# A change to a kernel

A Trainium2 kernel in Tile. Each change is traced through the code before it is run; then its result is given, and at the end why.

## The inputs

From the reference program:

~~~python
kernel_name = 'mk_decoder_postln_d1_seqx_r4_4fc5f6'
~~~

The reference program's inputs, by name, type and shape:

~~~text
x: float32 [2, 512, 1024]
ctx_4096: float32 [2, 1024, 1024]
L0_attn_wq: float32 [4096, 1024]
L0_attn_wk: float32 [1024, 1024]
L0_attn_wv: float32 [1024, 1024]
L0_attn_wo: float32 [1024, 4096]
L0_xattn_x1_scale: float32 [1]
L0_xattn_x1_zp: float32 [1]
L0_xattn_x2_scale: float32 [1]
L0_xattn_x2_zp: float32 [1]
L0_ffn_w_gate: float32 [2752, 1024]
L0_ffn_w_up: float32 [2752, 1024]
L0_ffn_w_down: float32 [1024, 2752]
~~~

## The kernel

This version passes the check below. Parts that the changes do not touch are left out, as marked.

~~~python
from contextlib import ExitStack
import concourse.bass as bass
import concourse.tile as tile
from concourse import mybir
from concourse.bass import ts
from concourse.masks import make_identity
from concourse._compat import with_exitstack
F32 = mybir.dt.float32
BF16 = mybir.dt.bfloat16
I32 = mybir.dt.int32
F32R = mybir.dt.float32r
AF = mybir.ActivationFunctionType
ALU = mybir.AluOpType
AX = mybir.AxisListType
PSUM = bass.MemoryType.PSUM
P = 128
B = 2
N = 512
NT = B * N
D = 1024
KC = D // P
NTT = NT // P
TPB = N // P
NQ = 32
NKV = 8
G = NQ // NKV
M = 1024
INTER = 2752
NCHUNK = INTER // P
REST = INTER - NCHUNK * P
# ... lines 31 to 36 stand in the diff
QMID = 128.0
MASKED = -3.0e38
def inverse_root(nc, pool, ve):
    sd = pool.tile([P, 1], F32, tag="ln_sd", name="ln_sd")
    nc.scalar.activation(sd, ve, AF.Sqrt)
    r0 = pool.tile([P, 1], F32, tag="ln_r0", name="ln_r0")
    nc.vector.reciprocal(r0, sd)
    c = pool.tile([P, 1], F32, tag="ln_c", name="ln_c")
    nc.vector.scalar_tensor_tensor(c, r0, r0, ve, ALU.mult, ALU.mult)
    nc.vector.tensor_scalar(c, c, -0.5, 1.5, ALU.mult, ALU.add)
    r = pool.tile([P, 1], F32, tag="ln_r", name="ln_r")
    nc.vector.tensor_tensor(r, r0, c, ALU.mult)
    return r
def layer_norm(nc, pool, x):
    stats = pool.tile([P, 2, 6], F32, tag="ln_stats", name="ln_stats")
    for h in range(2):
        nc.vector.bn_stats(stats[:, h, :], x[:, ts(h, HALF)])
# ... lines 54 to 56 left out
    nc.vector.tensor_scalar(ve, mv[:, 1:2], LN_EPS, None, ALU.add)
    r = inverse_root(nc, pool, ve)
    nc.vector.tensor_scalar(x, x, mv[:, 0:1], r, ALU.subtract, ALU.mult)
def strassen_right(nc, pool, x, name):
    b11, b12, b21, b22 = (x[:, ts(k, KH), ts(n, NH)] for k in range(2) for n in range(2))
    t = pool.tile([P, 3, KH, NH], F32, tag="t", name=name)
    t1, t2, t4 = (t[:, k] for k in range(3))
    nc.vector.tensor_tensor(t1, b12, b11, ALU.subtract)
    nc.vector.tensor_tensor(t2, b22, t1, ALU.subtract)
    nc.vector.tensor_tensor(b12, b22, b12, ALU.subtract)
    nc.vector.tensor_tensor(t4, b21, t2, ALU.subtract)
    return b11, b21, b22, t4, t1, t2, b12
def strassen_left(nc, pool, w, name):
    a11, a12, a21, a22 = (w[:, h, ts(k, KH)] for h in range(2) for k in range(2))
    s = pool.tile([P, 3, KH, P], F32, tag="s", name=name)
    s1, s2, s4 = (s[:, k] for k in range(3))
    nc.vector.tensor_tensor(s1, a21, a22, ALU.add)
    nc.vector.tensor_tensor(s2, s1, a11, ALU.subtract)
    nc.vector.tensor_tensor(a21, a11, a21, ALU.subtract)
    nc.vector.tensor_tensor(s4, a12, s2, ALU.subtract)
    return a11, a12, s4, a22, s1, s2, a21
def strassen(nc, psum, work, left, right, outs, name):
    c11, c12, c21, c22 = outs
    def product(ps, k, start):
        for c in range(KH):
            nc.tensor.matmul(ps, left[k - 1][:, c, :], right[k - 1][:, c, :],
                             start=start and c == 0, stop=c == KH - 1, skip_group_check=True)
    one, two = (psum.tile([P, NH], F32, tag="p", name=f"prod{h}_{name}") for h in range(2))
    p1, u2, u3 = (work.tile([P, NH], F32, tag=f"st{k}", name=f"st{k}_{name}", bufs=1) for k in range(3))
    product(one, 1, True)
    nc.scalar.copy(p1, one)
    yield
    product(two, 6, True)
    nc.vector.tensor_tensor(u2, two, p1, ALU.add)
    yield
    product(one, 2, False)
    nc.scalar.copy(c11, one)
    yield
    product(two, 7, False)
    nc.vector.tensor_tensor(u3, two, p1, ALU.add)
    yield
    three = psum.tile([P, NH], F32, tag="p", name=f"prod2_{name}")
    product(three, 5, True)
    nc.vector.tensor_tensor(c22, three, u3, ALU.add)
    yield
    product(two, 4, False)
    nc.vector.tensor_tensor(c21, two, p1, ALU.add)
    yield
    product(three, 3, False)
    nc.vector.tensor_tensor(c12, three, u2, ALU.add)
    yield
# ... lines 108 to 128 stand in the diff
        kvpool = ctx.enter_context(tc.tile_pool(name="a_kv", bufs=2))
        work = ctx.enter_context(tc.tile_pool(name="a_work", bufs=2))
# ... lines 131 to 142 stand in the diff
            _, g, j = order[n]
            w = wpool.tile([P, 2, KC, P], F32, tag="w", name=f"w_{n}")
            for h in range(2):
                src = (wv_d if h else wk_d)[g] if j == 0 else wq_d[g * G + 2 * (j - 1) + h]
                nc.sync.dma_start(out=w[:, h], in_=src)
            weights[n] = w
# ... lines 149 to 177 stand in the diff
            for c in range(KC):
                for h in range(2):
                    nc.tensor.matmul(ps[h], weights[0][:, h, c], x0[:, c], start=c == 0, stop=c == KC - 1)
            for h in range(2):
                nc.scalar.copy(outs[h], ps[h])
            load_weight(2)
            prepare(1)
            right[0] = strassen_right(nc, tpool, x0, "t_0")
        def project(n):
            b, g, j = order[n]
            if j == 0:
                c1 = kT[b, g] = kvpool.tile([P, N], F32, tag="kT", name=f"kT_{n}")
                c2 = vT[b, g] = kvpool.tile([P, N], F32, tag="vT", name=f"vT_{n}", bufs=1)
            else:
                c1, c2 = (qpool.tile([P, N], F32, tag="qT", name=f"qT_{n}_{h}") for h in range(2))
                qT[b, g, 2 * j - 2], qT[b, g, 2 * j - 1] = c1, c2
            if n == 0:
                project_first((c1, c2))
                yield
                return
            outs = c1[:, :NH], c1[:, NH:], c2[:, :NH], c2[:, NH:]
            for k, _ in enumerate(strassen(nc, ps_p, work, lefts.pop(n), right[b], outs, n)):
                if k == 0:
                    prepare(n + 1)
                elif k == 5:
                    load_weight(n + 2)
                yield
        def transpose_v(b, g):
            ps = ps_t.tile([P, TPB, P], F32, tag="t", name=f"vtr_{b}_{g}")
            for i in range(TPB):
                nc.tensor.transpose(ps[:, i, :], vT[b, g][:, ts(i, P)], ident)
            v[b, g] = kvpool.tile([P, TPB, P], F32, tag="v", name=f"v_{b}_{g}")
            nc.scalar.copy(v[b, g], ps)
# ... lines 211 to 217 left out
        def scores(b, g, i):
# ... lines 219 to 222 left out
            for h in range(G):
                nc.tensor.matmul(
                    ps[:, h, :width], qT[b, g, h][:, ts(i, P)], kT[b, g][:, lo : lo + width],
# ... lines 226 to 231 left out
            nc.vector.copy_predicated(
                s, mask_i.unsqueeze(1).to_broadcast([P, G, P]), ps[:, :, width - P : width]
            )
            top = work.tile([P, G], F32, tag="top", name=f"top_{b}_{g}_{i}")
            nc.vector.tensor_reduce(top, s, AX.X, ALU.max)
            nc.vector.tensor_scalar(top, top, -QSCALE, None, ALU.mult)
            total = work.tile([P, G], F32, tag="total", name=f"total_{b}_{g}_{i}")
            for h in range(G):
# ... lines 240 to 243 left out
            inv = work.tile([P, G], F32, tag="inv", name=f"inv_{b}_{g}_{i}")
            nc.vector.reciprocal(inv, total)
            nc.vector.tensor_tensor(s, s, inv.unsqueeze(2).to_broadcast([P, G, P]), ALU.mult)
            return s
        def transpose_p(b, g, i, s):
            ps = ps_t.tile([P, G, P], F32, tag="t", name=f"pt_{b}_{g}_{i}")
            for h in range(G):
                nc.tensor.transpose(ps[:, h, :], s[:, h, :], ident)
            cur = work.tile([P, G, P], F32, tag="cur", name=f"cur_{b}_{g}_{i}", bufs=1)
            if i == 0:
                nc.vector.tensor_copy(cur, ps)
                return cur, None
            prev = work.tile([P, G, P], F32, tag="prev", name=f"prev_{b}_{g}_{i}", bufs=1)
# ... lines 257 to 302 stand in the diff
        for k in range(4):
            nc.sync.dma_start(out=par[:, k : k + 1], in_=sc_d[k].partition_broadcast(P))
        self.inv = inv = one.tile([P, 4], F32, tag="inv", name="inv")
        nc.vector.reciprocal(inv[:, 0:1], par[:, 0:1])
        nc.vector.reciprocal(inv[:, 2:3], par[:, 2:3])
        self.s12 = one.tile([P, 1], F32, tag="s12", name="s12")
        nc.vector.tensor_tensor(self.s12, par[:, 0:1], par[:, 2:3], ALU.mult)
        self.c12 = c12 = one.tile([P, 2], F32, tag="c12", name="c12")
        for k in range(2):
            nc.vector.tensor_scalar(c12[:, k : k + 1], par[:, 2 * k + 1 : 2 * k + 2], -1.0, QMID, ALU.mult, ALU.add)
        self.kcc = one.tile([P, 1], F32, tag="kcc", name="kcc")
        nc.vector.scalar_tensor_tensor(self.kcc, c12[:, 0:1], float(M), c12[:, 1:2], ALU.mult, ALU.mult)
        self.down = one.tile([P, 1], F32, tag="down", name="down")
        nc.vector.memset(self.down, -(RND + QMID))
        self.a2, self.base = {}, {}
    def quantise(self, src, k, tmp, out, total=None):
        nc, inv, par = self.nc, self.inv, self.par
        nc.vector.tensor_scalar(tmp, src, inv[:, 2 * k : 2 * k + 1], par[:, 2 * k + 1 : 2 * k + 2], ALU.mult, ALU.add)
        nc.vector.tensor_scalar(tmp, tmp, 0.0, 255.0, ALU.max, ALU.min)
        nc.vector.tensor_scalar(tmp, tmp, RND, None, ALU.add)
        nc.scalar.activation(out, tmp, AF.Identity, bias=self.down, accum_out=total)
    def context(self, b):
        nc = self.nc
        one, raw, work, ps_p = self.pools
        a2 = self.a2[b] = []
        for c in range(KC):
            r = raw.tile([P, D], F32, tag="raw", name=f"raw_{b}_{c}")
            nc.sync.dma_start(out=r, in_=self.ctx_d[b, ts(c, P), :])
            a = one.tile([P, D], BF16, tag=f"a2_{c}", name=f"a2_{b}_{c}")
            self.quantise(r, 1, r, a)
            a2.append(a)
            yield
        base = self.base[b] = one.tile([P, D], F32, tag="base", name=f"base_{b}")
        for e in range(2):
            ps = ps_p.tile([P, HALF], F32, tag="p", name=f"cs_{b}_{e}")
            for c in range(KC):
# ... lines 339 to 348 stand in the diff
            tmp = raw.tile([P, D], F32, tag="raw", name=f"tmp_{t}")
            a1 = work.tile([P, D], BF16, tag="a1", name=f"a1_{t}", bufs=1)
            rows = work.tile([P, 1], F32, tag="rows", name=f"rows_{t}")
            self.quantise(x, 0, tmp, a1, rows)
            nc.vector.tensor_tensor(rows, rows, self.c12[:, 1:2], ALU.mult)
            yield
            a1T = work.tile([P, KC, P], BF16, tag="a1T", name=f"a1T_{t}", bufs=1)
            ps = ps_p.tile([P, KC, P], BF16, tag="p", name=f"q_{t}")
            for c in range(KC):
                nc.tensor.transpose(ps[:, c, :], a1[:, ts(c, P)], self.ident_bf)
            nc.scalar.copy(a1T, ps)
            yield
            for e in range(2):
                half = ts(e, HALF)
                ps = ps_p.tile([P, HALF], F32, tag="p", name=f"m_{t}_{e}")
                for c in range(KC):
                    nc.tensor.matmul(ps, a1T[:, c, :], a2[c][:, half], start=c == 0, stop=c == KC - 1)
                nc.vector.scalar_tensor_tensor(tmp[:, half], ps, rows, base[:, half], ALU.add, ALU.add)
                nc.vector.scalar_tensor_tensor(x[:, half], tmp[:, half], self.s12, x[:, half], ALU.mult, ALU.add)
            layer_norm(nc, work, x)
            yield
            for e in range(2):
                ps = ps_p.tile([P, KC // 2, P], F32, tag="p", name=f"x2_{t}_{e}")
# ... lines 372 to 390 stand in the diff
        def load_factors(u):
            m = units[u][1]
            w = wbig.tile([P, 7, KH, P], F32, tag="wbig", name=f"wgu_{u}")
            if m == NCHUNK:
                rest = w.rearrange("p a c i -> p (a c) i")[:, :KC]
                nc.sync.dma_start(out=rest, in_=rest_d)
                return rest
            nc.sync.dma_start(out=w[:, 0:2], in_=wgu_d[m, :, 0].rearrange("p (j c) i -> p j c i", j=2))
            nc.sync.dma_start(out=w[:, 2], in_=wgu_d[m, :, 1, KH:])
# ... lines 400 to 411 stand in the diff
            rows = P if m < NCHUNK else REST
            if rows < P:
                nc.gpsimd.memset(w[rows:], 0.0)
            nc.sync.dma_start(out=w[:rows], in_=wd_d[m * P : m * P + rows, :])
        def split(u):
            hi, lo = (wdp.tile([P, D], F32R, tag=tag, name=f"{tag}_{u}") for tag in ("hi", "lo"))
            nc.scalar.copy(hi, raw[u])
            nc.vector.tensor_tensor(lo, raw[u], hi.bitcast(F32), ALU.subtract)
            halves[u] = (hi, lo)
        def activate(u, g, up, h, g_to=None):
            n = g.shape[-1]
            if u not in acts:
                acts[u] = inter.tile([P, N], F32R, tag="act", name=f"act_{u}")
            act = acts[u] if h is None else acts[u][:, ts(h, NH)]
            a = work.tile([P, N], F32, tag="a", name=f"sg_{u}_{h}")[:, :n]
            nc.scalar.activation(a, g, AF.Sigmoid, scale=1.0 / 128.0)
            if g_to is None:
# ... lines 429 to 433 left out
            a = work.tile([P, N], F32, tag="a", name=f"mag_{u}_{h}")[:, :n]
            r = work.tile([P, N], F32, tag="r", name=f"rnd_{u}_{h}", bufs=1)[:, :n]
            nc.scalar.activation(a, g, AF.Abs)
            nc.scalar.activation(g, g, AF.Sign)
            nc.vector.tensor_scalar(r, a, RND, RND, ALU.add, ALU.subtract)
            nc.vector.tensor_tensor(a, r, a, ALU.is_gt)
            nc.vector.tensor_tensor(r, r, a, ALU.subtract)
            nc.vector.tensor_tensor(act, r, g, ALU.mult)
        def gate_up_tiles(u, h=None):
            n = N if h is None else NH
            return [work.tile([P, N], F32, tag=tag, name=f"{tag}_{u}_{h}")[:, :n] for tag in ("g", "u")]
        def rest_unit(u, b, h=None):
            n, cols = (N, slice(None)) if h is None else (NH, ts(h, NH))
            g, up = gate_up_tiles(u, h)
            nc.gpsimd.memset(g[REST:], 0.0)
            nc.gpsimd.memset(up[REST:], 0.0)
            ps = ps_gu.tile([P, N], F32, tag="p", name=f"rest_{u}_{h}")[:, :n]
            for c in range(KC):
                nc.tensor.matmul(ps, left[u][:, c], x2T[b][:, c, cols], start=c == 0, stop=c == KC - 1)
            nc.scalar.copy(g[:REST], ps[:REST])
            nc.scalar.copy(up[:REST], ps[REST:])
            activate(u, g, up, h)
        def whole_unit(u, b, h):
            pg, pu = (ps_gu.tile([P, NH], F32, tag="p", name=f"whole{k}_{u}_{h}") for k in range(2))
            for ps, w in zip((pg, pu), left[u]):
                for c in range(KC):
# ... lines 460 to 475 stand in the diff
                nc.vector.tensor_copy(acc[t][:, ts(e, HALF)], ps)
            else:
                nc.vector.tensor_tensor(acc[t][:, ts(e, HALF)], ps, acc[t][:, ts(e, HALF)], ALU.add)
# ... lines 479 to 485 stand in the diff
            nc.scalar.activation(y, y, AF.Sign)
            nc.vector.tensor_scalar(r, a, 128.0, RND, ALU.min, ALU.add)
            nc.vector.scalar_tensor_tensor(a, r, RND, a, ALU.subtract, ALU.is_gt)
            nc.vector.scalar_tensor_tensor(r, r, RND, a, ALU.subtract, ALU.subtract)
            nc.vector.tensor_tensor(r, r, y, ALU.mult)
            total = work.tile([P, 1], F32, tag="total", name=f"total_{t}")
            nc.vector.scalar_tensor_tensor(x, r, 127.0, x, ALU.min, ALU.add, accum_out=total)
            mean = work.tile([P, 1], F32, tag="mean", name=f"mean_{t}")
            nc.vector.tensor_scalar(mean, total, -1.0 / D, None, ALU.mult)
            nc.scalar.activation(y, x, AF.Square, bias=mean, accum_out=total)
            ve = work.tile([P, 1], F32, tag="ve", name=f"ve_{t}")
            nc.vector.tensor_scalar(ve, total, 1.0 / D, LN_EPS, ALU.mult, ALU.add)
            rs = inverse_root(nc, work, ve)
            shift = work.tile([P, 1], F32, tag="shift", name=f"shift_{t}")
            nc.vector.tensor_tensor(shift, mean, rs, ALU.mult)
            nc.scalar.activation(x, x, AF.Identity, bias=shift, scale=rs)
            nc.sync.dma_start(out=out[ts(t, P), :], in_=x)
        left[0] = load_factors(0)
        right, todo = {}, []
        for u, (b, m) in enumerate(units[:split_at]):
            load_down(u)
            if u + 1 < split_at:
                left[u + 1] = load_factors(u + 1)
            else:
                load_tail()
            if m == 0:
                right[b] = strassen_right(nc, tpool, x2T[b], f"t2_{b}")
            if m == NCHUNK:
                rest_unit(u, b)
            else:
                g, up = gate_up_tiles(u)
# ... lines 517 to 564 stand in the diff
    nc.vector.tensor_copy(ident_bf, ident)
    ones_bf = const.tile([P, P], BF16, tag="ones_bf", name="ones_bf")
    nc.gpsimd.memset(ones_bf, 1.0)
    ones = const.tile([P, P], F32, tag="ones", name="ones")
    nc.gpsimd.memset(ones, 1.0)
    mask = const.tile([P, P], F32, tag="mask", name="mask")
    nc.gpsimd.affine_select(
        out=mask, in_=ones, compare_op=ALU.is_ge, fill=0.0, base=0, pattern=[[-1, P]], channel_multiplier=1
    )
    mask_i = const.tile([P, P], I32, tag="mask_i", name="mask_i")
    nc.vector.tensor_copy(mask_i, mask)
    keep_cur = const.tile([P, P], F32, tag="keep_cur", name="keep_cur")
    nc.gpsimd.affine_select(
        out=keep_cur, in_=ones, compare_op=ALU.is_ge, fill=0.0, base=0, pattern=[[1, P]], channel_multiplier=-1
    )
    keep_prev = const.tile([P, P], F32, tag="keep_prev", name="keep_prev")
# ... lines 581 to 589 stand in the diff
        ctx.enter_context(tc.tile_pool(name="b_one", bufs=1)),
        ctx.enter_context(tc.tile_pool(name="b_raw", bufs=1)),
# ... lines 592 to 603 stand in the diff
            w = pool.tile([P, 2, 2, 2, P], F32, tag="w", name=f"raw_{m}_{k}")
            for h in range(2):
                for j in range(2):
                    c = j * KH + k
                    nc.sync.dma_start(out=w[:, h, j], in_=wgu[m, :, h, c : c + 2])
            return w
        ahead = load(*steps[0])
        for n, (m, k) in enumerate(steps):
            w = ahead
            if n + 1 < len(steps):
                ahead = load(*steps[n + 1])
# ... lines 615 to 621 stand in the diff
            nc.vector.tensor_tensor(s3_, a11, a21, ALU.subtract)
            nc.vector.tensor_tensor(s4_, a12, s2_, ALU.subtract)
# ... lines 624 to 645 stand in the diff
    from concourse.bass_utils import run_bass_kernel_spmd
    a = {k: np.asarray(v) for k, v in inputs.items()}
    x = a["x"].reshape(NT, D)
    def heads(w, n):
        return w.reshape(n, P, KC, P).transpose(0, 3, 2, 1)
    gu = np.stack([a["L0_ffn_w_gate"], a["L0_ffn_w_up"]]).reshape(2, INTER, KC, P)
    wgu = gu[:, : NCHUNK * P].reshape(2, NCHUNK, P, KC, P).transpose(1, 4, 0, 3, 2)
    wgu_rest = gu[:, NCHUNK * P :].reshape(2 * REST, KC, P).transpose(2, 1, 0)
    wd = a["L0_ffn_w_down"].T
    arrays = {
        "x": x,
        "xT": x.T,
        "ctx": a["ctx_4096"],
# ... lines 659 to 665 stand in the diff
        "z2": a["L0_xattn_x2_zp"],
        "wgu": wgu,
        "wgu_rest": wgu_rest,
        "wd": wd,
    }
    arrays = {f"in_{k}_dram": np.ascontiguousarray(v) for k, v in arrays.items()}
    nc = bacc.Bacc("TRN2", target_bir_lowering=False, num_devices=1, dynamic_dma_scratch_size=1024)
    args = [
        nc.dram_tensor(k, v.shape, mybir.dt.from_np(v.dtype), kind="ExternalInput").ap()
        for k, v in arrays.items()
    ]
    args.append(nc.dram_tensor("out_dram", (NT, D), F32, kind="ExternalOutput").ap())
    with tile.TileContext(nc) as tc:
        decoder_layer(tc, *args)
    r = run_bass_kernel_spmd(nc, [arrays], core_ids=[0])
    return r.results[0]["out_dram"].reshape(B, N, D)
~~~

## The check

Each version is built for the chip and then run in the instruction-level simulator with its race detector on. The run must end, and the outputs must be finite and agree with the reference within bounds. A version can fail by a data race, a semaphore race, a deadlock, NaN or inf, wrong values, a read of memory that it has not written, or a refusal by the build. The simulator fills memory that was never written with NaN and refuses most reads of bytes that still belong to an earlier tile. Tile gives a tile its slot at its first write; tiles of one tag take their slots in the order in which the code first writes them, while other ready work may be reordered; a deadlock over slots is found when the kernel is built.

## Change 1, to the kernel above

~~~diff
--- before.py
+++ after.py
@@ -31,6 +31,7 @@
 HALF = 512
 KH = KC // 2
 NH = N // 2
+Q4 = D // 4
 LN_EPS = 1e-5
 QSCALE = P ** -0.5
 RND = 8388608.0
@@ -108,21 +109,26 @@
 class Background:
     def __init__(self):
         self.queue = []
-    def add(self, steps):
-        self.queue.append(steps)
-    def step(self, n=1):
-        while n and self.queue:
+    def add(self, steps, share=1):
+        self.queue.append([steps, share, 0])
+    def step(self):
+        while self.queue:
+            item = self.queue[0]
+            item[2] += 1
+            if item[2] % item[1]:
+                return
             try:
-                next(self.queue[0])
-                n -= 1
+                next(item[0])
+                return
             except StopIteration:
                 self.queue.pop(0)
     def drain(self):
         while self.queue:
-            self.step()
-def attention(nc, tc, consts, xres, xbuf, tpool, wbig, ps_p, dram, between):
+            for _ in self.queue.pop(0)[0]:
+                pass
+def attention(nc, tc, consts, xbuf, tpool, ps_p, dram, kept, complete, between):
     ident, mask_i, keep_cur, keep_prev = consts
-    x_d, xT_d, wq_d, wk_d, wv_d, wo_d = dram
+    xT_d, wq_d, wk_d, wv_d = dram
     with ExitStack() as ctx:
         wpool = ctx.enter_context(tc.tile_pool(name="a_w", bufs=2))
         qpool = ctx.enter_context(tc.tile_pool(name="a_q", bufs=8))
@@ -131,12 +137,11 @@
         ps_s = ctx.enter_context(tc.tile_pool(name="ps_s", bufs=1, space=PSUM))
         ps_t = ctx.enter_context(tc.tile_pool(name="ps_t", bufs=1, space=PSUM))
         ps_o = ctx.enter_context(tc.tile_pool(name="ps_o", bufs=1, space=PSUM))
-        ps_y = ctx.enter_context(tc.tile_pool(name="ps_y", bufs=2, space=PSUM))
         groups = [(b, g) for b in range(B) for g in range(NKV)]
         STEPS = 6
         PAIRS = 1 + G // 2
         order = [(b, g, j) for b, g in groups for j in range(PAIRS)]
-        weights, lefts, wos, right = {}, {}, {}, {}
+        weights, lefts, right = {}, {}, {}
         def load_weight(n):
             if n >= len(order):
                 return
@@ -149,29 +154,18 @@
         def prepare(n):
             if n < len(order):
                 lefts[n] = strassen_left(nc, wpool, weights[n], f"s_{n}")
-        def load_wo(m):
-            if m >= len(groups):
-                return
-            g = groups[m][1]
-            w = wbig.tile([P, G, D], F32, tag="wbig", name=f"wo_{m}")
-            nc.sync.dma_start(out=w, in_=wo_d[g * G : (g + 1) * G].rearrange("h p o -> p h o"))
-            wos[m] = w
         def load_x(b):
             xT = xbuf.tile([P, KC, N], F32, tag=f"x{b}", name=f"xT{b}")
             for c in range(KC):
                 if b == 0 and c % 2 == 0:
                     for h, src in enumerate((wk_d, wv_d)):
                         nc.sync.dma_start(out=weights[0][:, h, c : c + 2], in_=src[0][:, c : c + 2])
-                nc.sync.dma_start(out=xT[:, c, :], in_=xT_d[ts(c, P), ts(b, N)])
+                queue = nc.scalar if b == 0 else nc.sync
+                queue.dma_start(out=xT[:, c, :], in_=xT_d[ts(c, P), ts(b, N)])
             return xT
-        def load_res(b):
-            for t in range(b * TPB, (b + 1) * TPB):
-                nc.sync.dma_start(out=xres[t], in_=x_d[ts(t, P), :])
         weights[0] = wpool.tile([P, 2, KC, P], F32, tag="w", name="w_0")
         x0 = load_x(0)
         load_weight(1)
-        load_wo(0)
-        load_res(0)
         qT, kT, vT, v = {}, {}, {}, {}
         def project_first(outs):
             ps = [ps_p.tile([P, N], F32, tag="p", name=f"first{h}") for h in range(2)]
@@ -257,46 +251,121 @@
             nc.vector.tensor_tensor(cur, ps, keep_cur.unsqueeze(1).to_broadcast([P, G, P]), ALU.mult)
             nc.vector.tensor_tensor(prev, ps, keep_prev.unsqueeze(1).to_broadcast([P, G, P]), ALU.mult)
             return cur, prev
+        outputs = {}
         def weigh(b, g, i, cur, prev):
             ps = ps_o.tile([P, G, P], F32, tag="o", name=f"o_{b}_{g}_{i}")
             nc.tensor.matmul(ps, v[b, g][:, i, :], cur, start=True, stop=prev is None)
             if prev is not None:
                 nc.tensor.matmul(ps, v[b, g][:, i - 1, :], prev, start=False, stop=True)
-            oT = work.tile([P, G, P], F32, tag="oT", name=f"oT_{b}_{g}_{i}")
-            nc.scalar.copy(oT, ps)
-            return oT
-        def output(m, t, oT):
-            for e in range(2):
-                ps = ps_y.tile([P, HALF], F32, tag="y", name=f"y_{m}_{t}_{e}")
-                for h in range(G):
-                    nc.tensor.matmul(ps, oT[:, h, :], wos[m][:, h, ts(e, HALF)], start=h == 0, stop=h == G - 1)
-                nc.vector.tensor_tensor(xres[t][:, ts(e, HALF)], ps, xres[t][:, ts(e, HALF)], ALU.add)
+            if i == 0:
+                outputs[b, g] = work.tile([P, 4, 2, NH], F32, tag="oT", name=f"oT_{b}_{g}")
+            half, place = divmod(i, 2)
+            nc.scalar.copy(outputs[b, g][:, ts(half, 2), :, ts(place, P)], ps.rearrange("p (k j) t -> p k j t", k=2))
+        def keep(b, g):
+            o = outputs[b, g]
+            a11, a12, a21, a22 = (o[:, k] for k in range(4))
+            t = work.tile([P, 3, 2, NH], F32, tag="oS", name=f"oS_{b}_{g}", bufs=1)
+            s4, s1, s2 = (t[:, k] for k in range(3))
+            nc.vector.tensor_tensor(s1, a21, a22, ALU.add)
+            nc.vector.tensor_tensor(s2, s1, a11, ALU.subtract)
+            nc.vector.tensor_tensor(a21, a11, a21, ALU.subtract)
+            nc.vector.tensor_tensor(s4, a12, s2, ALU.subtract)
+            to = kept[b]
+            for k, src in ((slice(0, 2), o[:, 0:2]), (slice(3, 4), o[:, 3:4]), (slice(4, 6), t[:, 1:3]),
+                           (slice(6, 7), o[:, 2:3]), (slice(2, 3), t[:, 0:1])):
+                nc.sync.dma_start(out=to[:, k, g], in_=src)
         for _ in pieces(0):
             pass
-        pending = None
         for m, (b, g) in enumerate(groups):
             if m + 1 == NKV:
                 x1 = load_x(1)
-                load_res(1)
                 right[1] = strassen_right(nc, tpool, x1, "t_1")
             rest = pieces(m + 1) if m + 1 < len(groups) else iter(())
             for i in range(TPB):
                 s = scores(b, g, i)
-                for _ in range(2):
+                for _ in range(4):
                     next(rest, None)
-                if pending is not None:
-                    output(*pending)
+                between(b, g, i)
                 cur, prev = transpose_p(b, g, i, s)
-                for _ in range(STEPS - 2 if i < TPB - 1 else STEPS * TPB):
+                between(b, g, i)
+                for _ in range(STEPS - 4 if i < TPB - 1 else STEPS * TPB):
                     next(rest, None)
-                pending = (m, b * TPB + i, weigh(b, g, i, cur, prev))
-                if i == 1:
-                    load_wo(m + 1)
+                weigh(b, g, i, cur, prev)
                 between(b, g, i)
-        output(*pending)
+            keep(b, g)
+            if g == NKV - 1:
+                complete.add(b)
+def project_out(nc, b, xres, spaces, psum, kept, complete, wo_d, sums, x_d):
+    respool, stream, work = spaces
+    LAST = NKV // 2 - 1
+    steps = [(q, k, s) for q in range(2) for k in (1, 6, 2, 7, 5, 4, 3) for s in range(LAST + 1)]
+    steps[:8] = [(0, k, s) for k in (1, 6) for s in range(LAST)] + [(0, k, LAST) for k in (1, 6)]
+    loaded = {}
+    def load(n):
+        if n >= len(steps):
+            return
+        q, k, s = steps[n]
+        left = stream.tile([P, 2, 2, P], F32, tag="left", name=f"ol_{b}_{n}")
+        nc.sync.dma_start(out=left, in_=kept[:, k - 1, ts(s, 2), :, ts(q, P)])
+        right = stream.tile([P, 2, 2, HALF], F32, tag="right", name=f"or_{b}_{n}")
+        src = wo_d[(0, 2, 3)[k - 1]] if k <= 3 else sums[:, k - 4]
+        nc.sync.dma_start(out=right, in_=src[:, ts(s, 2)])
+        loaded[n] = left, right
+    while b and (b - 1, "tokens") not in complete:
+        yield
+    load(0)
+    yield
+    x = respool.tile([P, TPB, D], F32, tag="xres", name=f"xres{b}")
+    for i in range(TPB):
+        nc.sync.dma_start(out=x[:, i], in_=x_d[ts(b * TPB + i, P), :])
+        xres[b * TPB + i] = x[:, i]
+    for n, (q, k, s) in enumerate(steps):
+        while n + 1 < len(steps) and steps[n + 1][2] == LAST and b not in complete:
+            yield
+        load(n + 1)
+        left, right = loaded.pop(n)
+        if s == 0:
+            if k in (1, 6, 5):
+                ps = psum.tile([P, HALF], F32, tag="p", name=f"y_{b}_{n}")
+                if k == 1:
+                    one = ps
+                    p1, u2, u3 = (work.tile([P, HALF], F32, tag=f"y{j}", name=f"y{j}_{b}_{n}") for j in range(3))
+                elif k == 6:
+                    two = ps
+                else:
+                    three = ps
+        ps = one if k in (1, 2) else three if k in (5, 3) else two
+        for c in range(4):
+            nc.tensor.matmul(
+                ps, left[:, c // 2, c % 2], right[:, c // 2, c % 2],
+                start=k in (1, 6, 5) and s == 0 and c == 0, stop=s == LAST and c == 3,
+                skip_group_check=True,
+            )
+        if s == LAST:
+            c11, c12, c21, c22 = (x[:, 2 * h + q, ts(e, HALF)] for h in range(2) for e in range(2))
+            add = lambda out, in0, in1: nc.vector.tensor_tensor(out, in0, in1, ALU.add)
+            if k == 1:
+                nc.scalar.copy(p1, one)
+            elif k == 6:
+                add(u2, two, p1)
+            elif k == 2:
+                add(c11, one, c11)
+            elif k == 7:
+                add(u3, two, p1)
+            elif k == 5:
+                add(u3, three, u3)
+                add(c22, u3, c22)
+            elif k == 4:
+                add(p1, two, p1)
+                add(c21, p1, c21)
+            else:
+                add(u2, three, u2)
+                add(c12, u2, c12)
+                complete.add((b, q))
+        yield
 class Cross:
-    def __init__(self, nc, consts, pools, xres, ctx_d, sc_d):
-        self.nc, self.pools, self.xres, self.ctx_d = nc, pools, xres, ctx_d
+    def __init__(self, nc, consts, pools, xres, ctx_d, sc_d, spill):
+        self.nc, self.pools, self.xres, self.ctx_d, self.spill = nc, pools, xres, ctx_d, spill
         self.ident, self.ident_bf, self.ones_bf = consts
         one = pools[0]
         self.par = par = one.tile([P, 4], F32, tag="par", name="par")
@@ -339,10 +408,12 @@
                 nc.tensor.matmul(ps, self.ones_bf, a2[c][:, ts(e, HALF)], start=c == 0, stop=c == KC - 1)
             nc.vector.tensor_scalar(base[:, ts(e, HALF)], ps, self.c12[:, 0:1], self.kcc, ALU.mult, ALU.add)
         yield
-    def tokens(self, b, x2T):
+    def tokens(self, b, x2T, complete):
         nc, a2, base = self.nc, self.a2[b], self.base[b]
         one, raw, work, ps_p = self.pools
-        for i in range(TPB):
+        for i in (0, 2, 1, 3):
+            while (b, i % 2) not in complete:
+                yield
             t = b * TPB + i
             x = self.xres[t]
             layer_norm(nc, work, x)
@@ -372,19 +443,22 @@
                 for c in range(KC // 2):
                     nc.tensor.transpose(ps[:, c, :], x[:, ts(e * (KC // 2) + c, P)], self.ident)
                 nc.scalar.copy(x2T[:, ts(e, KC // 2), ts(i, P)], ps)
+            if t in self.spill:
+                nc.sync.dma_start(out=self.spill[t], in_=x)
             yield
-def feed_forward(nc, tc, xres, x2T, tpool, wbig, gate_up, wd_d, pools, out, between):
+def feed_forward(nc, tc, xres, spill, x2T, tpool, gate_up, wd_d, pools, out, between):
     wgu_d, rest_d, sums = gate_up
-    raw_pool, ps_p = pools[1], pools[3]
+    raw_pool = pools[1]
     with ExitStack() as ctx:
         accp = ctx.enter_context(tc.tile_pool(name="c_acc", bufs=1))
         work = ctx.enter_context(tc.tile_pool(name="c_work", bufs=2))
-        inter = ctx.enter_context(tc.tile_pool(name="c_inter", bufs=6))
-        wdp = ctx.enter_context(tc.tile_pool(name="c_wd", bufs=4))
+        inter = ctx.enter_context(tc.tile_pool(name="c_inter", bufs=5))
+        wdp = ctx.enter_context(tc.tile_pool(name="c_wd", bufs=3))
+        wbig = ctx.enter_context(tc.tile_pool(name="c_gu", bufs=2))
         ps_gu = ctx.enter_context(tc.tile_pool(name="ps_gu", bufs=4, space=PSUM))
         ps_d = ctx.enter_context(tc.tile_pool(name="ps_d", bufs=2, space=PSUM))
         PER = NCHUNK + 1
-        TAIL = 3
+        TAIL = 2
         units = [(b, m) for b in range(B) for m in range(PER)]
         split_at = len(units) - TAIL
         acc, left, raw, halves, acts = {}, {}, {}, {}, {}
@@ -400,12 +474,11 @@
             nc.sync.dma_start(out=w[:, 3:7], in_=sums[m])
             return [w[:, k] for k in (0, 1, 6, 2, 3, 4, 5)]
         def load_tail():
-            w = [wbig.tile([P, 7 * KH, P], F32, tag="wbig", name=f"wtail{k}") for k in range(2)]
-            for k in range(2):
-                nc.sync.dma_start(out=w[k][:, : 2 * KC], in_=wgu_d[NCHUNK - 2 + k].rearrange("p h c i -> p (h c) i"))
-                left[split_at + k] = w[k][:, :KC], w[k][:, KC : 2 * KC]
-            left[split_at + 2] = w[0][:, 2 * KC : 3 * KC]
-            nc.sync.dma_start(out=left[split_at + 2], in_=rest_d)
+            u = split_at
+            w = wbig.tile([P, 2 * KC, P], F32, tag="wbig", name="wtail")
+            nc.sync.dma_start(out=w, in_=wgu_d[NCHUNK - 1].rearrange("p h c i -> p (h c) i"))
+            left[u] = w[:, :KC], w[:, KC:]
+            left[u + 1] = load_factors(u + 1)
         def load_down(u):
             m = units[u][1]
             w = raw[u] = wdp.tile([P, D], F32, tag="wd", name=f"wd_{u}", bufs=1)
@@ -460,16 +533,13 @@
                     nc.tensor.matmul(ps, w[:, c], x2T[b][:, c, ts(h, NH)], start=c == 0, stop=c == KC - 1)
             g, _ = gate_up_tiles(u, h)
             activate(u, pg, pu, h, g)
-        def products(ps, us, i, e, start, stop):
-            parts = [(acts[v], half) for v in us for half in halves[v]]
-            for k, (act, half) in enumerate(parts):
-                nc.tensor.matmul(ps, act[:, ts(i, P)], half[:, ts(e, HALF)], start=start and k == 0,
-                                 stop=stop and k == len(parts) - 1)
         def down(us, i, e):
             b, m = units[us[0]]
             t = b * TPB + i
             ps = ps_d.tile([P, HALF], F32, tag="d", name=f"d_{us[0]}_{i}_{e}")
-            products(ps, us, i, e, True, True)
+            parts = [(acts[v], half) for v in us for half in halves[v]]
+            for k, (act, half) in enumerate(parts):
+                nc.tensor.matmul(ps, act[:, ts(i, P)], half[:, ts(e, HALF)], start=k == 0, stop=k == len(parts) - 1)
             if m == 0:
                 if e == 0:
                     acc[t] = accp.tile([P, D], F32, tag=f"acc{i}", name=f"acc{t}")
@@ -479,7 +549,12 @@
             if us[-1] % PER == NCHUNK and e == 1:
                 finish(t)
         def finish(t):
-            y, x = acc[t], xres[t]
+            y = acc[t]
+            if t in spill:
+                x = work.tile([P, D], F32, tag="fin_x", name=f"fin_x_{t}", bufs=1)
+                nc.sync.dma_start(out=x, in_=spill[t])
+            else:
+                x = xres[t]
             a = wdp.tile([P, D], F32, tag="wd", name=f"fin_{t}", bufs=1)
             r = raw_pool.tile([P, D], F32, tag="raw", name=f"fin_r_{t}")
             nc.scalar.activation(a, y, AF.Abs, scale=128.0)
@@ -517,48 +592,38 @@
                 outs = g[:, :NH], g[:, NH:], up[:, :NH], up[:, NH:]
                 for k, _ in enumerate(strassen(nc, ps_gu, work, left.pop(u), right[b], outs, u)):
                     if k == (0 if m == 0 else 3):
-                        n = len(todo) if m % 2 or m == 0 else len(todo) // 2
-                        for args in todo[:n]:
+                        for args in todo:
                             down(*args)
-                        todo = todo[n:]
-                    if k in (1, 5):
-                        between()
+                        todo = []
+                    between(k)
                 activate(u, g, up, None)
             split(u)
             if m % 2:
-                assert not todo or m == NCHUNK
-                todo += [((u - 1, u), i, e) for i in range(TPB) for e in range(2)]
-        last = range(split_at - 1, len(units))
+                assert not todo
+                todo = [((u - 1, u), i, e) for i in range(TPB) for e in range(2)]
         for h in range(2):
             where = [(i, e) for i in range(h * TPB // 2, (h + 1) * TPB // 2) for e in range(2)]
-            ps = {}
             for u in range(split_at, len(units)):
                 if h == 0:
                     load_down(u)
                 if u == len(units) - 1:
-                    for k, (i, e) in enumerate(where):
-                        pool, tag = (ps_d, "d") if k < 2 else (ps_p, "p")
-                        ps[i, e] = pool.tile([P, HALF], F32, tag=tag, name=f"d_{h}_{k}")
-                        products(ps[i, e], last[:2], i, e, True, False)
                     rest_unit(u, 1, h)
                 else:
                     whole_unit(u, 1, h)
-                    if u == split_at and h == 0:
-                        for args in todo:
-                            down(*args)
+                    for args in todo:
+                        down(*args)
+                    todo = []
                 if h == 0:
                     split(u)
             for i, e in where:
-                products(ps[i, e], last[2:], i, e, False, True)
-                a = acc[TPB + i][:, ts(e, HALF)]
-                nc.vector.tensor_tensor(a, ps[i, e], a, ALU.add)
-                if e == 1:
-                    finish(TPB + i)
+                down((split_at, split_at + 1), i, e)
 @with_exitstack
 def decoder_layer(ctx, tc, x, xT, ctx_kv, wq, wk, wv, wo, s1, z1, s2, z2, wgu, wgu_rest, wd, out):
     nc = tc.nc
     const = ctx.enter_context(tc.tile_pool(name="const", bufs=1))
     resid = ctx.enter_context(tc.tile_pool(name="resid", bufs=1))
+    stream = ctx.enter_context(tc.tile_pool(name="stream", bufs=2))
+    y_work = ctx.enter_context(tc.tile_pool(name="y_work", bufs=1))
     ident = const.tile([P, P], F32, tag="ident", name="ident")
     make_identity(nc, ident)
     ident_bf = const.tile([P, P], BF16, tag="ident_bf", name="ident_bf")
@@ -581,9 +646,8 @@
     nc.gpsimd.affine_select(
         out=keep_prev, in_=ones, compare_op=ALU.is_gt, fill=0.0, base=0, pattern=[[-1, P]], channel_multiplier=1
     )
-    xres = [resid.tile([P, D], F32, tag=f"xres{t}", name=f"xres{t}") for t in range(NTT)]
+    xres = {}
     xbuf = ctx.enter_context(tc.tile_pool(name="xbuf", bufs=1))
-    wbig = ctx.enter_context(tc.tile_pool(name="wbig", bufs=2))
     tpool = ctx.enter_context(tc.tile_pool(name="tpool", bufs=1))
     scratch = ctx.enter_context(tc.tile_pool(name="scratch", bufs=1, space=bass.MemoryType.DRAM))
     pools = (
@@ -592,12 +656,38 @@
         ctx.enter_context(tc.tile_pool(name="b_work", bufs=2)),
         ctx.enter_context(tc.tile_pool(name="ps_p", bufs=2, space=PSUM)),
     )
-    cross = Cross(nc, (ident, ident_bf, ones_bf), pools, xres, ctx_kv, (s1, z1, s2, z2))
-    behind, ahead = Background(), Background()
-    x2T, sums = {}, []
+    spill = {t: scratch.tile([P, D], F32, tag=f"spill{t}", name=f"spill{t}") for t in range(TPB)}
+    kept = [scratch.tile([P, 7, NKV, 2, NH], F32, tag=f"kept{b}", name=f"kept{b}") for b in range(B)]
+    cross = Cross(nc, (ident, ident_bf, ones_bf), pools, xres, ctx_kv, (s1, z1, s2, z2), spill)
+    behind, aside, ahead = Background(), Background(), Background()
+    x2T, sums, complete = {}, [], set()
+    wo_sums = scratch.tile([P, 4, NKV, 2, HALF], F32, tag="wo_sums", name="wo_sums")
+    def output(b, psum):
+        return project_out(nc, b, xres, (resid, stream, y_work), psum, kept[b], complete, wo, wo_sums, x)
     def cross_tokens(b):
         x2T[b] = xbuf.tile([P, KC, N], F32, tag=f"x{b}", name=f"x2T{b}")
-        yield from cross.tokens(b, x2T[b])
+        yield from cross.tokens(b, x2T[b], complete)
+        complete.add((b, "tokens"))
+    def sum_output_weights(pool):
+        steps = [(g, j, q) for g in range(NKV) for j in range(2) for q in range(2)]
+        def load(g, j, q):
+            w = pool.tile([P, 4, Q4], F32, tag="w", name=f"wo_{g}_{j}_{q}")
+            nc.sync.dma_start(out=w, in_=wo[:, :, g, j, ts(q, Q4)].rearrange("k p e -> p k e"))
+            return w
+        ahead = load(*steps[0])
+        for n, (g, j, q) in enumerate(steps):
+            w = ahead
+            if n + 1 < len(steps):
+                ahead = load(*steps[n + 1])
+            b11, b12, b21, b22 = (w[:, k] for k in range(4))
+            t = pool.tile([P, 4, Q4], F32, tag="s", name=f"wo_sum_{g}_{j}_{q}")
+            t4, t1, t2, t3 = (t[:, k] for k in range(4))
+            nc.vector.tensor_tensor(t1, b12, b11, ALU.subtract)
+            nc.vector.tensor_tensor(t2, b22, t1, ALU.subtract)
+            nc.vector.tensor_tensor(t3, b22, b12, ALU.subtract)
+            nc.vector.tensor_tensor(t4, b21, t2, ALU.subtract)
+            nc.sync.dma_start(out=wo_sums[:, :, g, j, ts(q, Q4)], in_=t)
+            yield
     def sum_weights(pool):
         steps = [(m, k) for m in range(NCHUNK) for k in range(0, KH, 2)]
         def load(m, k):
@@ -615,7 +705,7 @@
             if k == 0:
                 sums.append(scratch.tile([P, 4, KH, P], F32, tag=f"sums{m}", name=f"sums{m}"))
             a11, a12, a21, a22 = (w[:, h, j] for h in range(2) for j in range(2))
-            s = pool.tile([P, 4, 2, P], F32, tag="s", name=f"sum_{m}_{k}", bufs=1)
+            s = pool.tile([P, 4, 2, P], F32, tag="s", name=f"sum_{m}_{k}")
             s1_, s2_, s3_, s4_ = (s[:, q] for q in range(4))
             nc.vector.tensor_tensor(s1_, a21, a22, ALU.add)
             nc.vector.tensor_tensor(s2_, s1_, a11, ALU.subtract)
@@ -624,22 +714,36 @@
             nc.sync.dma_start(out=sums[m][:, :, k : k + 2], in_=s)
             yield
     def in_attention(b, g, i):
-        if (b, g, i) == (0, 2, 0):
-            behind.add(cross.context(0))
-        if (b, g, i) == (1, 0, 1):
-            behind.add(cross_tokens(0))
-            behind.add(cross.context(1))
+        calls[0] += 1
+        if (b, g, i) == (0, 2, 0) and calls[0] % 3 == 1:
+            behind.add(cross.context(0), 3)
+        if (b, g, i) == (1, 0, 1) and calls[0] % 3 == 1:
+            behind.add(output(0, ps_y))
+            behind.add(output(1, pools[3]))
+            aside.add(cross_tokens(0))
         behind.step()
-        if g or i:
+        if calls[0] % 3 == 0:
+            aside.step()
+        if calls[0] % 3 == 0 and (b or g or i):
             ahead.step()
-    with tc.tile_pool(name="s_prep", bufs=2) as prep:
+            if b:
+                ahead.step()
+    calls = [0]
+    with tc.tile_pool(name="s_prep", bufs=2) as prep, tc.tile_pool(name="ps_y", bufs=2, space=PSUM) as ps_y:
+        ahead.add(sum_output_weights(prep))
         ahead.add(sum_weights(prep))
-        attention(nc, tc, (ident, mask_i, keep_cur, keep_prev), xres, xbuf, tpool, wbig, pools[3],
-                  (x, xT, wq, wk, wv, wo), in_attention)
-        behind.drain()
+        attention(nc, tc, (ident, mask_i, keep_cur, keep_prev), xbuf, tpool, pools[3],
+                  (xT, wq, wk, wv), kept, complete, in_attention)
+        aside.drain()
         ahead.drain()
-    behind.add(cross_tokens(1))
-    feed_forward(nc, tc, xres, x2T, tpool, wbig, (wgu, wgu_rest, sums), wd, pools, out, behind.step)
+    def in_feed_forward(k):
+        if k in (1, 5):
+            aside.step()
+        elif k != 3:
+            behind.step()
+    aside.add(cross.context(1))
+    aside.add(cross_tokens(1))
+    feed_forward(nc, tc, xres, spill, x2T, tpool, (wgu, wgu_rest, sums), wd, pools, out, in_feed_forward)
 def kernel(**inputs):
     import numpy as np
     import concourse.bacc as bacc
@@ -659,7 +763,7 @@
         "wq": heads(a["L0_attn_wq"], NQ),
         "wk": heads(a["L0_attn_wk"], NKV),
         "wv": heads(a["L0_attn_wv"], NKV),
-        "wo": a["L0_attn_wo"].T.reshape(NQ, P, D),
+        "wo": a["L0_attn_wo"].T.reshape(NKV, 2, 2, P, 2, HALF).transpose(1, 4, 3, 0, 2, 5).reshape(4, P, NKV, 2, HALF),
         "s1": a["L0_xattn_x1_scale"],
         "z1": a["L0_xattn_x1_zp"],
         "s2": a["L0_xattn_x2_scale"],
~~~

### Trace

1. Hunks in order.
- `Q4 = 256`.
- `Background`: per-item `share`; `drain` exhausts generators.
- `attention`: loses `ps_y`, `wo`, the residual loads and `output`; xT for b=0 moves to the scalar queue.
- `weigh`/`keep`: `oT` becomes [P,4,2,256], new `oS`, stores to DRAM `kept[b]`; `between` runs three times per tile.
- `project_out`: pools `stream`, `y_work`, `resid`; PSUM `ps_y` or `ps_p`.
- `Cross.tokens`: order 0,2,1,3, waits on `complete`, spill to DRAM.
- `feed_forward`: TAIL 2, `inter` 5, `wdp` 3, own `wbig`, `fin_x`.
- `decoder_layer`: three queues, `wo_sums`, `sum_output_weights`; host layout of `wo`.

2. Is `wo` laid out as its readers expect? Rows of `wo.T` are (g, a, j, p) and columns (e, col). `.transpose(1, 4, 3, 0, 2, 5)` gives (a, e, p, g, j, col), so `wo[k]` with k = 2a+e is b11, b12, b21, b22. `(0, 2, 3)[k - 1]` picks b11, b21, b22. `t4, t1, t2, t3` sit in slots 0 to 3, and `sums[:, k - 4]` maps k=4,5,6,7 to t4, t1, t2, t3. This is the order of `strassen_right`.

3. The left side. `weigh` writes slots `ts(half, 2)` from (k j), so slot 2*half+k is a11..a22, where half selects tiles 0,1 or 2,3. `keep` stores a11,a12 in 0,1; s4 in 2; a22 in 3; s1,s2 in 4,5; the overwritten a21 (s3) in 6. That matches `left[k - 1]`. The in-place a21 write follows the s1 read. `ts(q, P)` picks tile 2h+q, and `x[:, 2 * h + q, ...]` agrees.

4. The sums. `one` gives p1, then p1+p2 for c11. `two` holds p6, then p6+p7, then plus p4. u2 = p6+p1 and u3 = p6+p7+p1. c22 = p5+u3, c21 = p6+p7+p4+p1, c12 = p5+p3+u2. With t4 = b21 - t2 the sign of p4 is right. `start` is set only at s=0, c=0 of k=1, 6, 5, each in its own bank, so one group's start does not clear another's bits; the PSUM page of the Trainium skill says a start clears the whole bank on the quadrants written. The reordered first eight steps still begin each of k=1 and k=6 at s=0.

5. Is `wo_sums` written before it is read? `sum_output_weights` has 8*2*2 = 32 steps. `ahead` steps once per tile in batch 0 except the first: 31. At call 99 (b=1, g=0, i=0) it steps twice: the 32nd sum, then the start of `sum_weights`. `output(0)` is added at call 100 (33 tiles * 3 + 1, and 100 % 3 == 1). The writer is ahead by one call. This is tight, yet closed.

6. Does `output(0)` end before `ps_y` closes, and can `aside.drain()` spin on a missing `complete`? `context(0)` begins at call 25 with share 3 and needs about 30 calls, so `behind` is empty at 100. `complete` holds 0 since the end of g=7. Call 100 loads, calls 101 to 156 run n=0..55, so (0,0) appears at call 128 and (0,1) at call 156. `tokens(0)` yields four times per tile. Aside steps at 129..150 do tiles 0 and 2; 153 waits; 156..177 do tiles 1 and 3; 180 adds (0,"tokens"). The drain meets an empty queue, and `ps_y` has no later user, since `output(1)` takes `pools[3]`.

7. `output(1)` leaves its wait at call 181, within g=7. n=0..4 finish at 182..186; n=5 stops at `steps[n + 1][2] == LAST and b not in complete`. The reads so far have s ≤ 2, groups 0..5 of `kept[1]`, stored by earlier `keep` calls. Group 6,7 reads come after `complete.add(1)`. The new `xres` tile reuses the one slot of batch 0, whose last readers, including the `spill` store, were coded by call 180.

8. Feed forward: does `output(1)` finish in time? 21 strassen units in batch 0 give 84 behind steps and 42 aside steps. Behind needs 51 more steps for n=5..55: (1,0) at step 23, about unit 5; (1,1) at step 51, about unit 12. Aside spends 9 on `context(1)`, then waits, does tiles 0 and 2, waits again, and ends near step 34. `x2T[1]` is full before unit 22 calls `strassen_right`.

9. Can PSUM slots of `ps_p` deadlock? There `output(1)` keeps `one` and `two` open while token tiles are queued on the same tag. A token tile first written after `two` waits for `one`, freed by `add(c11, one, c11)`. That add needs k=2's matmuls, its stream loads and x's own slice. Would token work on x block it? During q=1 it touches `x[:, 1]` and `x[:, 3]`, while ready tokens touch 0 and 2: disjoint columns. Other ready work may overtake the waiting matmul. `three` then takes whichever slot frees, and `two` closes after k=4. No cycle appears, provided dependencies go by region.

10. The tail. split_at is 42. At u=41 `load_tail` writes `wtail` (16*128, smaller than the slot) and `load_factors(43)`; two `wbig` slots hold these once unit 41's matmuls end. m=19 is odd, so todo holds (40,41) and is cleared after `whole_unit(42)`, before `split(42)`. Halves live at once stay at three or fewer; acts at most four of five. Single-slot `wd`: `finish(0..3)` in unit 22 waits for `split(22)`, which depends only on its load and a hi/lo slot; 20 and 21 hold two of three, so it proceeds. `fin_x` reads `spill[t]`, stored in `tokens(0)`.

11. Banks. Attention: `ps_p` 2, `ps_y` 2, then `ps_s`, `ps_t`, `ps_o`, with the same two-bank `ps_y` merely opened elsewhere. Feed forward: 2 + 4 + 2 = 8.

12. SBUF in feed forward, visible tags, per partition. Persistent: const 3584; resid 16384; stream 20480; y_work 6144; xbuf 32768; t 12288; b_one 20480; raw 4096; a1 and a1T 4096: 120320. Phase: acc 16384; work 3072+8192+4096+2048+4096 = 21504; act 10240; hi, lo, wd 28672; wbig 28672: 105472. Sum 225792, plus about 1.3 KiB of small tiles at 32 bytes: near 227100. Against 229376 less the 1024 bytes of scratch the kernel requests, 228352, it fits by roughly 1.2 KiB. Attention: w and s 28672, q 16384, kv 10240, st 3072, s 4096, cur and prev 4096, oT and oS 22528, prep 16384: 105472 as well. Its few small tiles leave similar room, though some work lines are left out.

13. Operands. The scalar-queue load is a plain copy, which the DMA page of the Trainium skill allows from that queue. Each vector add takes at most one PSUM input. DRAM tiles are ordered by Tile as `sums` is.

14. Weighing: no line fails. The riskiest access is the first read of `wo_sums`, closed by the double `ahead.step()` when b is 1. The thin SBUF margin and shared `ps_p` remain small doubts. The forecast is a pass.

Verdict before the run: it passes the check (chance of passing: 83 in 100).

### Result

The version passed the check.

## Why change 1 passed

A near version deadlocked:

~~~text
DeadlockException: Deadlock detected!
Tile xres1_5720 (needed by I-5721, InstDMACopy from kernel.py::318) is waiting for a slot of tag 'xres' of pool 'resid' (bufs=1); all of that tag's slots are held by xres0_3196.
Tile w_46_6069 (needed by I-6070, InstDMACopy from kernel.py::152) is waiting for a slot of tag 'w' of pool 'a_w' (bufs=2); all of that tag's slots are held by w_44_5748, w_45_5973.
Tile s_45_5993 (needed by I-5994, InstTensorTensor from kernel.py::74) is waiting for a slot of tag 's' of pool 'a_w' (bufs=2); all of that tag's slots are held by s_43_5689, s_44_5840.
[cut]
~~~

From that version to this one:

~~~diff
--- before.py
+++ after.py
@@ -312,4 +312,6 @@
         nc.sync.dma_start(out=right, in_=src[:, ts(s, 2)])
         loaded[n] = left, right
+    while b and (b - 1, "tokens") not in complete:
+        yield
     load(0)
     yield
@@ -666,4 +668,5 @@
         x2T[b] = xbuf.tile([P, KC, N], F32, tag=f"x{b}", name=f"x2T{b}")
         yield from cross.tokens(b, x2T[b], complete)
+        complete.add((b, "tokens"))
     def sum_output_weights(pool):
         steps = [(g, j, q) for g in range(NKV) for j in range(2) for q in range(2)]
~~~

The most fragile place is the handover from `output(0)` to `output(1)`. The pool `resid` has one slot for tag `xres`, and `output(1)` also takes its sums from `pools[3]`, the two-slot pool that the projections and the token work use.

`output(0)` writes its last step at call 156, but `tokens(0)` still accesses its `x` at calls 162 to 177. The wait `while b and (b - 1, "tokens") not in complete` holds `output(1)` until `complete.add((b, "tokens"))` runs at call 180, so it starts at call 181.

Without these lines it starts at call 157 and writes `xres1` at call 158. The message shows that tile waiting on `xres0`, the only slot. Likely the cycle closes through `pools[3]`. `one` opens at call 158 and `two` at call 161, and freeing `one` needs `add(c11, one, c11)`, hence `xres1`. The token tiles coded from call 162 need those same slots before `xres0` can be released. Projections starve too, which fits `w_46` and `s_45` in the message.

In the passing version `output(1)` also parks with both sums open, but in group 15, where `rest` is `iter(())` and no projection follows. The rule comes from the check's account of slots and from the message, whose printed part does not name `pools[3]`.

On a chip. No chip run of this version is shown, and a pass in the simulator leaves that open.

The trace in hindsight. The forecast was right. Step 7 decided it: the wait ends at call 181, after the last coded use of `xres0`.

Step 5 is false in "The writer is ahead by one call". The first read of `wo_sums` is `load(3)` at call 103, four calls after the 32nd sum at call 99. Step 14 is therefore false in "closed by the double `ahead.step()`": the first of the two steps at call 99 already makes the 32nd sum, and the second only starts `sum_weights`, so a single step would place it at call 99 as well. It also named the wrong riskiest access.

Step 9 examined token tiles but not the projections that share `ps_p` while `output(1)` is parked. The empty `rest` in group 15 closes that.

The result settles the SBUF fit of step 12, which rested partly on left-out lines, and the slot cycle doubted in step 9.

To carry over. When a generator opens a tile in a one-slot tag, check that every access to the earlier tile is already coded, or depends neither on the new tile nor on work that waits behind it. Check too which shared PSUM slots it holds while parked and who still needs them.
